# A change to a kernel

A Trainium2 kernel in Tile. Each change is traced through the code before it is run; then its result is given, and at the end why.

## The inputs

From the reference program:

~~~python
kernel_name = 'mk_cond_resid_d1_seqx_r4_d36b50'
def setup_inputs(seed: int=0):
    np.random.seed(seed)
    _w = jnp.asarray
    def _rec_inputs():
        import jax
        import jax.numpy as jnp
        _rk = jax.random.key(seed)
        x = -0.0005207 + 1.001 * jax.random.normal(jax.random.fold_in(_rk, 1), (8, 512, 256), jnp.float32)
        _lenS = 512 - jax.random.randint(jax.random.fold_in(_rk, 7), (8,), 0, max(1, 512 // 4) + 1, jnp.int32)
        _lenS2 = 512 - jax.random.randint(jax.random.fold_in(_rk, 8), (8,), 0, max(1, 512 // 4) + 1, jnp.int32)
        fside_Bx8_0 = jax.random.uniform(jax.random.fold_in(_rk, 11), (8, 8), jnp.float32, 0.0, 0.556406)
        condB_sharedgateprob = jax.random.uniform(jax.random.fold_in(_rk, 12), (8,), jnp.float32, 0.0, 0.794948)
        return (x, fside_Bx8_0, condB_sharedgateprob)
    x, fside_Bx8_0, condB_sharedgateprob = _rec_inputs()
    def _L0_cond_setup():
        import jax, jax.numpy as jnp
        import numpy as np
        E, B, S, D, F = (8, 2, 256, 256, 1024)
        key = jax.random.key(seed)
        ks = jax.random.split(key, 9)
        sc_d = 1.0 / np.sqrt(D)
        sc_f = 1.0 / np.sqrt(F)
        hidden_states = jax.random.normal(ks[0], (B, S, D), dtype=jnp.float32)
        gating_probs = jax.nn.softmax(jax.random.normal(ks[1], (B, E), dtype=jnp.float32), axis=-1)
        shared_gate_prob = jax.nn.sigmoid(jax.random.normal(ks[2], (B, 1), dtype=jnp.float32))
        Wg = jax.random.normal(ks[3], (E, D, F), dtype=jnp.float32) * sc_d
        Wu = jax.random.normal(ks[4], (E, D, F), dtype=jnp.float32) * sc_d
        Wd = jax.random.normal(ks[5], (E, F, D), dtype=jnp.float32) * sc_f
        Sg = jax.random.normal(ks[6], (D, F), dtype=jnp.float32) * sc_d
        Su = jax.random.normal(ks[7], (D, F), dtype=jnp.float32) * sc_d
        Sd = jax.random.normal(ks[8], (F, D), dtype=jnp.float32) * sc_f
        return {'hidden_states': hidden_states, 'gating_probs': gating_probs, 'shared_gate_prob': shared_gate_prob, 'Wg': Wg, 'Wu': Wu, 'Wd': Wd, 'Sg': Sg, 'Su': Su, 'Sd': Sd}
    _L0_cond_all = _L0_cond_setup()
    _L0_cond_in = {k: v for k, v in _L0_cond_all.items() if k in ('Wg', 'Wu', 'Wd', 'Sg', 'Su', 'Sd')}
    del _L0_cond_all
    return {'x': x, 'fside_Bx8_0': fside_Bx8_0, 'condB_sharedgateprob': condB_sharedgateprob, 'L0_cond_Wg': _L0_cond_in['Wg'], 'L0_cond_Wu': _L0_cond_in['Wu'], 'L0_cond_Wd': _L0_cond_in['Wd'], 'L0_cond_Sg': _L0_cond_in['Sg'], 'L0_cond_Su': _L0_cond_in['Su'], 'L0_cond_Sd': _L0_cond_in['Sd']}
~~~

## The kernel

This version passes the check below.

~~~python
from contextlib import ExitStack
import concourse.bass as bass
import concourse.tile as tile
from concourse import mybir
from concourse.bass import ts
from concourse.masks import make_identity
from concourse._compat import with_exitstack
F32 = mybir.dt.float32
AF = mybir.ActivationFunctionType
ALU = mybir.AluOpType
PSUM = bass.MemoryType.PSUM
@with_exitstack
def kernel_body(
    ctx: ExitStack,
    tc: tile.TileContext,
    x: bass.AP,
    gates: bass.AP,
    shared_gate: bass.AP,
    Wg: bass.AP,
    Wu: bass.AP,
    Wd: bass.AP,
    Sg: bass.AP,
    Su: bass.AP,
    Sd: bass.AP,
    out: bass.AP,
):
    nc = tc.nc
    B, S, D = x.shape
    E, _, F = Wg.shape
    P = 128
    HS = S // 2
    NT = S // P
    NE = E + 1
    NR = 4
    NH = B // NR
    C8 = (0.0, 0.5, -0.5, 1.0, -1.0, 2.0, -2.0, 4.0)
    CD = (0.0, 1.0, -1.0, 2.0)
    const = ctx.enter_context(tc.tile_pool(name="const", bufs=1))
    wpool = ctx.enter_context(tc.tile_pool(name="w", bufs=5))
    upool = ctx.enter_context(tc.tile_pool(name="u", bufs=4))
    fpool = ctx.enter_context(tc.tile_pool(name="wf", bufs=4))
    xpool = ctx.enter_context(tc.tile_pool(name="x4", bufs=4))
    vpool = ctx.enter_context(tc.tile_pool(name="v", bufs=3))
    pdpool = ctx.enter_context(tc.tile_pool(name="pd", bufs=4))
    hpool = ctx.enter_context(tc.tile_pool(name="h", bufs=5))
    sumpool = ctx.enter_context(tc.tile_pool(name="sum", bufs=9))
    tpool = ctx.enter_context(tc.tile_pool(name="t", bufs=1))
    apool = ctx.enter_context(tc.tile_pool(name="ap", bufs=1))
    vspool = ctx.enter_context(tc.tile_pool(name="vs", bufs=5))
    spool = ctx.enter_context(tc.tile_pool(name="s", bufs=3))
    dpool = ctx.enter_context(tc.tile_pool(name="d", bufs=5))
    udpool = ctx.enter_context(tc.tile_pool(name="ud", bufs=2))
    iopool = ctx.enter_context(tc.tile_pool(name="io", bufs=2))
    dram = ctx.enter_context(
        tc.tile_pool(name="dram", bufs=1, space=bass.MemoryType.DRAM)
    )
    ps_g = ctx.enter_context(tc.tile_pool(name="ps_g", bufs=3, space=PSUM))
    ps_o = ctx.enter_context(tc.tile_pool(name="ps_o", bufs=1, space=PSUM))
    ps_s = ctx.enter_context(tc.tile_pool(name="ps_s", bufs=1, space=PSUM))
    ident = const.tile([P, P], F32, name="ident")
    make_identity(nc, ident)
    gp = nc.gpsimd
    ve = nc.vector
    paced = [False]
    def behind_in_order(ins, name):
        tc.add_manual_dep(
            ins.ins, name,
            mybir.DependencyInfo(
                mybir.DependencyClass.NoSync, mybir.DependencyReason.DATA
            ),
        )
    def transfer(to, at):
        ins = nc.sync.dma_start(to, at)
        if paced[0]:
            traced = reversed(nc.cur_bb.bb.instructions)
            product = next(i for i in traced if i.engine == mybir.EngineType.PE)
            behind_in_order(ins, product.name)
    def mm(to, w, b, start):
        nc.tensor.matmul(to, w, b, start=start, stop=True, skip_group_check=True)
    def weights(e):
        return (Wg[e], Wu[e], Wd[e]) if e < E else (Sg, Su, Sd)
    coef = const.tile([P, NE, B], F32, name="coef")
    gt = const.tile([P, B, E], F32, name="gt")
    sgt = const.tile([P, B], F32, name="sgt")
    def load_gates():
        nc.scalar.dma_start(
            gt.rearrange("p b e -> p (b e)"),
            gates.rearrange("b e -> (b e)").partition_broadcast(P),
        )
        nc.scalar.dma_start(sgt, shared_gate.partition_broadcast(P))
    def make_coef():
        rest = const.tile([P, B], F32, name="rest")
        gp.tensor_scalar(rest, sgt, -1.0, 1.0, ALU.mult, ALU.add)
        for e in range(E):
            gp.tensor_tensor(coef[:, e, :], gt[:, :, e], rest, ALU.mult)
        gp.tensor_copy(coef[:, E, :], sgt)
    def new_po(name):
        return ps_o.tile([P, S], F32, tag="po", name=name)
    def new_stage(name):
        return ps_s.tile([P, S], F32, tag="st", name=name)
    def new_g(m, name):
        return ps_g.tile([P, S], F32, tag=f"g{m}", name=name)
    def touch_banks():
        banks = [
            pool.tile([P, S], F32, tag=tag, name=f"touch{tag}{k}")
            for pool, tag, n in (
                (ps_g, "g0", 3), (ps_g, "g1", 3), (ps_o, "po", 1), (ps_s, "st", 1)
            )
            for k in range(n)
        ]
        zero = spool.tile([P, 2 * S], mybir.dt.bfloat16, tag="sg", name="zero")[:, :S]
        ve.memset(zero, 0.0)
        warm = const.tile([P, 1], F32, name="warm")
        nc.scalar.activation(warm, ident[:, 0:1], AF.Silu)
        for bank in banks:
            nc.tensor.matmul(bank, zero[:, 0:P], zero, start=True, stop=True)
    hub_dram, form_dram = {}, {}
    hub = {}
    def dram_tile(name, shape):
        return dram.tile(shape, F32, tag=name, name=name)
    def first_rows(rows):
        for b in range(NR):
            pool = xpool if b < 2 else iopool
            xv = hub[b] = pool.tile(
                [P, 2, S], F32, tag="x4" if b < 2 else "io", name=f"xv{b}_0"
            )
            for k in (1, 0):
                pt = (new_po if k else new_stage)(f"ptx{b}_{k}")
                at = pt.rearrange("d (l t h) -> d t h l", l=4, h=32)
                for t in range(NT):
                    nc.tensor.transpose(at[:, t], rows[b][:, t, ts(k, P)], ident)
                if k == 1:
                    nc.scalar.copy(xv[:, 1], pt)
                    continue
                for s in range(2):
                    c = C8[2 * b + s]
                    if c == 0.0:
                        ve.tensor_copy(xv[:, 0, ts(s, HS)], pt[:, ts(s, HS)])
                    else:
                        ve.scalar_tensor_tensor(
                            xv[:, 0, ts(s, HS)], xv[:, 1, ts(s, HS)], -c,
                            pt[:, ts(s, HS)], ALU.mult, ALU.add,
                        )
            to = hub_dram[0, b] = dram_tile(f"xd0_{b}", [P, 2, S])
            transfer(to, xv)
            yield
    class Unit:
        pass
    units = []
    for h in range(NH):
        for e in range(NE):
            u = Unit()
            u.n, u.h, u.e = len(units), h, e
            u.opens, u.closes = e == 0, e == NE - 1
            u.name = f"{h}_{e}"
            u.WR, u.WD, u.Pt, u.Dt, u.rows, u.cols, u.HB, u.X = ({} for _ in range(8))
            u.UD, u.V, u.S = {}, {}, {}
            units.append(u)
    def half(t, s):
        return t[:, ts(s, HS)]
    def load_weights(u, b):
        t = u.WR[b] = wpool.tile([P, 2, 2, 2, P], F32, tag="w", name=f"w{u.name}_{b}")
        for m in range(2):
            transfer(
                t[:, m].rearrange("p k j f -> p k (j f)"),
                weights(u.e)[m][:, ts(b, 2 * P)].rearrange("(k p) f -> p k f", p=P),
            )
    def make_at(u, b):
        t = u.WR[b]
        first = 1 if C8[2 * b] == 0.0 else 0
        st = new_stage(f"at{u.name}_{b}").rearrange("p (m j f) -> p m j f", m=2, j=2)
        for j in range(first, 2):
            nc.scalar.mul(st[:, :, j], t[:, :, 0, j], C8[2 * b + j])
        ve.tensor_tensor(
            t[:, :, 1, first:], st[:, :, first:], t[:, :, 1, first:], ALU.add
        )
    def load_d(u, b):
        t = u.WD[b] = dpool.tile([P, 2, D], F32, tag="wd", name=f"wd{u.name}_{b}")
        transfer(
            t,
            weights(u.e)[2][2 * b * P : (2 * b + 2) * P].rearrange("(c p) d -> p c d", p=P),
        )
        if CD[b] != 0.0:
            ve.scalar_tensor_tensor(
                t[:, :, P:], t[:, :, :P], CD[b], t[:, :, P:], ALU.mult, ALU.add
            )
    def form_d(u, b, b2):
        made = u.UD[b, b2] = udpool.tile(
            [P, 2, 3, P], F32, tag="ud", name=f"ud{u.name}_{b}{b2}"
        )
        U = made[:, :, 0]
        gp.tensor_tensor(U, u.WD[b][:, :, P:], u.WD[b2][:, :, P:], ALU.subtract)
        d = CD[b] - CD[b2]
        if d != 1.0:
            gp.tensor_scalar(U, U, 1.0 / d, 0.0, ALU.mult, ALU.add)
        for r, row in enumerate((b, b2)):
            gp.tensor_tensor(made[:, :, 1 + r], U, u.WD[row][:, :, :P], ALU.subtract)
    accs = [{} for _ in range(NH)]
    def tile_of(h, key):
        accs[h][key] = apool.tile(
            [P, S], F32, tag=f"acc{key[0]}{key[1]}", name=f"acc{key[0]}{key[1]}_{h}"
        )
        return accs[h][key]
    def put(h, key, bank, s):
        acc = accs[h]
        if key not in acc:
            if s == 1.0:
                nc.scalar.copy(tile_of(h, key), bank)
            else:
                nc.scalar.mul(tile_of(h, key), bank, s)
        elif s == 1.0:
            ve.tensor_add(acc[key], bank, acc[key])
        elif s == -1.0:
            ve.tensor_sub(acc[key], acc[key], bank)
        else:
            ve.scalar_tensor_tensor(acc[key], bank, s, acc[key], ALU.mult, ALU.add)
    class Task:
        def __init__(self, u, kind, b, b2=None, k=None):
            self.u, self.kind, self.b, self.b2, self.k = u, kind, b, b2, k
            self.name = f"{kind}{b}{'' if b2 is None else b2}{'' if k is None else k}_{u.name}"
            self.bank, self.other = {}, {}
            if kind == "C":
                self.i, self.js = 2 * b + k, (2 * b2, 2 * b2 + 1)
                self.key = b, b2, k
            elif kind == "S":
                self.i, self.js = 2 * b, (2 * b + 1,)
                self.key = b, b, 0
            self.w = P * len(self.js) if kind != "H" else 0
        def load(self):
            u = self.u
            if self.kind == "H":
                if u.n:
                    t = self.xv = xpool.tile([P, 2, S], F32, tag="x4", name=f"xv{self.name}")
                    transfer(t, hub_dram[u.h, self.b])
                else:
                    self.xv = hub[self.b]
                return
            n = len(self.js)
            self.v = vpool.tile([P, n, HS], F32, tag="v", name=f"v{self.name}")
            self.vb = xpool.tile([P, 2, n, HS], F32, tag="x4", name=f"vb{self.name}")
            if (u.h, self.key) in form_dram:
                at = form_dram[u.h, self.key]
                transfer(self.v, at[:, 0])
                transfer(self.vb, at[:, 1:3])
                return
            xi, xj = hub[self.b], hub[self.js[0] // 2]
            si = self.i % 2
            vi, Bi = half(xi[:, 0], si), half(xi[:, 1], si)
            if n == 2:
                ve.tensor_tensor(
                    self.v, vi.unsqueeze(1).to_broadcast([P, 2, HS]),
                    xj[:, 0].rearrange("p (j s) -> p j s", j=2), ALU.subtract,
                )
            else:
                ve.tensor_tensor(self.v[:, 0], vi, half(xj[:, 0], 1), ALU.subtract)
            for q, j in enumerate(self.js):
                d = C8[self.i] - C8[j]
                ve.scalar_tensor_tensor(
                    self.vb[:, 0, q], half(xj[:, 1], j % 2), d, self.v[:, q],
                    ALU.mult, ALU.add,
                )
                ve.scalar_tensor_tensor(
                    self.vb[:, 1, q], Bi, -d, self.v[:, q], ALU.mult, ALU.subtract
                )
            at = form_dram[u.h, self.key] = dram_tile(
                f"xf{u.h}_{''.join(map(str, self.key))}", [P, 3, n, HS]
            )
            transfer(at[:, 0], self.v)
            transfer(at[:, 1:3], self.vb)
        def form_u(self):
            u, n = self.u, len(self.js)
            at_i = u.WR[self.b][:, :, 1, self.i % 2]
            t = self.U = upool.tile([P, 2, n, P], F32, tag="u", name=f"u{self.name}")
            st = new_stage(f"su{self.name}").rearrange("p (q m f) -> p m q f", m=2, q=2)
            for q, j in enumerate(self.js):
                d = C8[self.i] - C8[j]
                if d == 1.0:
                    nc.scalar.copy(st[:, :, q], at_i)
                else:
                    nc.scalar.mul(st[:, :, q], at_i, 1.0 / d)
            for q, j in enumerate(self.js):
                d = C8[self.i] - C8[j]
                at_j = u.WR[j // 2][:, :, 1, j % 2]
                ve.scalar_tensor_tensor(
                    t[:, :, q], at_j, -1.0 / d, st[:, :, q], ALU.mult, ALU.add
                )
        def form_w(self, r):
            u, n = self.u, len(self.js)
            if n == 1:
                if r == 0:
                    t = self.Ws = fpool.tile([P, 2, 2, P], F32, tag="wf", name=f"w{self.name}")
                    gp.tensor_tensor(
                        t, self.U.to_broadcast([P, 2, 2, P]),
                        u.WR[self.b][:, :, 0], ALU.subtract,
                    )
                    self.W = t[:, :, 0:1], t[:, :, 1:2]
                return
            if r == 0:
                self.W = []
            t = fpool.tile([P, 2, 2, P], F32, tag="wf", name=f"w{self.name}_{r}")
            a_i = u.WR[self.b][:, :, 0, self.i % 2].unsqueeze(2).to_broadcast([P, 2, 2, P])
            gp.tensor_tensor(
                t, self.U, a_i if r == 0 else u.WR[self.b2][:, :, 0], ALU.subtract
            )
            self.W.append(t)
        def seed(self, m):
            if self.kind == "H":
                return
            u = self.u
            if self.kind == "S":
                if m == 0:
                    return
                bank = self.bank[0] = new_g(1, f"b{self.name}")
                p = u.Pt[self.b]
                bank = bank.rearrange("p (m s) -> p m s", m=2)
                nc.scalar.copy(bank, p[:, :, HS:])
                ve.tensor_sub(bank, bank, p[:, :, :HS])
                return
            bank = self.bank[m] = new_g(m, f"b{self.name}_{m}")
            nc.scalar.copy(bank, u.Pt[self.b2][:, m])
            pi = u.Pt[self.b][:, m, ts(self.k, HS)]
            bank = bank.rearrange("p (j s) -> p j s", j=2)
            ve.tensor_sub(bank, bank, pi.unsqueeze(1).to_broadcast([P, 2, HS]))
        def stage1(self, m):
            u = self.u
            if self.kind == "H":
                t, xv = u.WR[self.b], self.xv
                bank = self.bank[m] = new_g(m, f"b{self.name}_{m}")
                for j in range(2):
                    mm(half(bank, j), t[:, m, 0, j], half(xv[:, 0], j), j == 0)
                if m == 0:
                    u.Pt[self.b] = pdpool.tile([P, 2, S], F32, tag="P", name=f"P{self.name}")
                    u.Dt[self.b] = pdpool.tile([P, 2, S], F32, tag="D", name=f"D{self.name}")
                nc.scalar.copy(u.Pt[self.b][:, m], bank)
            elif self.kind == "S":
                if m:
                    return
                bank = self.bank[0]
                for n in range(2):
                    mm(half(bank, n), self.U[:, n, 0], self.v[:, 0], False)
            else:
                bank = self.bank[m]
                for q in range(2):
                    mm(half(bank, q), self.U[:, m, q], self.v[:, q], False)
        def take(self, m):
            if self.kind == "C":
                other = self.other[m] = new_g(m, f"o{self.name}_{m}")
                ve.tensor_sub(other, self.u.Dt[self.b2][:, m], self.bank[m])
            elif self.kind == "S" and m:
                bank, other = self.bank[0], self.other[0]
                ve.tensor_sub(
                    other.rearrange("p (m s) -> p m s", m=2),
                    self.u.Dt[self.b][:, :, HS:],
                    bank.rearrange("p (m s) -> p m s", m=2),
                )
        def silu(self, bank):
            s = spool.tile([P, S], F32, tag="sg", name=f"sg{self.name}_{nc.next_id() if False else len(sgs)}")
            sgs.append(0)
            nc.scalar.activation(s, bank, AF.Silu)
            return s
        def feature(self, to, s, row, bank):
            b = NR * self.u.h + row
            ve.scalar_tensor_tensor(
                to, s, coef[:, self.u.e, b : b + 1], bank, ALU.mult, ALU.mult
            )
        def stage2(self, m, r):
            u, b, b2 = self.u, self.b, self.b2
            if self.kind == "H":
                if r:
                    return
                t, xv, bank = u.WR[b], self.xv, self.bank[m]
                for j in range(2):
                    mm(half(bank, j), t[:, m, 1, j], half(xv[:, 1], j), False)
                if m == 0:
                    self.sg = self.silu(bank)
                else:
                    R = u.rows[b] = sumpool.tile([P, 2, S], F32, tag="sum", name=f"r{b}_{u.name}")
                    diag = R.rearrange("p e (h s) -> p (e h) s", h=2)[:, 0:4:3]
                    self.feature(
                        diag, self.sg.rearrange("p (h s) -> p h s", h=2), b,
                        bank.rearrange("p (h s) -> p h s", h=2),
                    )
                nc.scalar.copy(u.Dt[b][:, m], bank)
            elif self.kind == "S":
                if m == 0:
                    return
                bank = self.other[0] if r == 0 else self.bank[0]
                for n in range(2):
                    mm(half(bank, n), self.W[r][:, n, 0], self.vb[:, r, 0], False)
                if r == 1:
                    as2 = bank.rearrange("p (m s) -> p m s", m=2)
                    ve.tensor_add(as2, as2, u.Dt[b][:, :, :HS])
                s = spool.tile([P, S], F32, tag="sg", name=f"sg{self.name}_{r}")[:, :HS]
                nc.scalar.activation(s, half(bank, 0), AF.Silu)
                R = u.rows[b]
                self.feature(half(R[:, r], 1 - r), s, b, half(bank, 1))
            else:
                bank = self.other[m] if r == 0 else self.bank[m]
                for q in range(2):
                    mm(half(bank, q), self.W[r][:, m, q], self.vb[:, r, q], False)
                if r == 1:
                    as2 = bank.rearrange("p (j s) -> p j s", j=2)
                    ve.tensor_add(
                        as2, as2,
                        u.Dt[b][:, m, ts(self.k, HS)].unsqueeze(1).to_broadcast([P, 2, HS]),
                    )
                if m == 0:
                    s = spool.tile([P, S], F32, tag="sg", name=f"sg{self.name}_{r}")
                    nc.scalar.activation(s, bank, AF.Silu)
                    self.other["s", r] = s
                    return
                s = self.other["s", r]
                for key in ((b, b2), (b2, b)):
                    if key not in u.HB:
                        u.HB[key] = hpool.tile(
                            [P, 2, S], F32, tag="h", name=f"h{key[0]}{key[1]}_{u.name}"
                        )
                if r == 0:
                    self.feature(u.HB[b, b2][:, self.k], s, b2, bank)
                else:
                    self.feature(
                        u.HB[b2, b][:, :, ts(self.k, HS)],
                        s.rearrange("p (j s) -> p j s", j=2), b,
                        bank.rearrange("p (j s) -> p j s", j=2),
                    )
        def finish(self):
            u, b, b2 = self.u, self.b, self.b2
            if self.kind != "C" or self.k == 0:
                return
            t = u.X[b, b2] = tpool.tile([P, 2, S], F32, tag="t", name=f"X{b}{b2}_{u.name}")
            for q in range(2):
                st = new_stage(f"sx{b}{b2}{q}_{u.name}")
                nc.scalar.copy(st, u.HB[b2, b][:, q])
                ve.tensor_sub(t[:, q], st, u.HB[b, b2][:, q])
            for what in (("c", b2, (b, b2)), ("c", b, (b2, b)), ("r", b, (b, b2)), ("r", b2, (b2, b))):
                sums.append((u, *what))
    sgs = []
    sums = []
    def add_sum():
        u, which, n, at = sums.pop(0)
        if which == "r":
            gp.tensor_tensor(u.rows[n], u.rows[n], u.HB[at], ALU.add)
            return
        first = n not in u.cols
        if first:
            u.cols[n] = sumpool.tile([P, 2, S], F32, tag="sum", name=f"c{n}_{u.name}")
        gp.tensor_tensor(
            u.cols[n], u.rows[n] if first else u.cols[n], u.HB[at], ALU.add
        )
    def flush_sums(u, n):
        while any(w is u and k == n for w, _, k, _ in sums):
            add_sum()
    kept = {}
    def keep(u, key):
        kept[u.h, key] = dram_tile(f"kept{u.h}{key[0]}{key[1]}", [P, S])
        transfer(kept[u.h, key], accs[u.h][key])
    def carried_dram(u, name, b, b2):
        key = u.h, (name, b, b2)
        if key not in kept:
            kept[key] = dram_tile(f"k{u.h}{name}{b}{b2}", [P, S])
        return kept[key]
    def load_carried(u, name, b, b2):
        t = u.V[name, b, b2] = vspool.tile(
            [P, S], F32, tag="vs", name=f"{name}{b}{b2}_{u.name}"
        )
        if not u.opens:
            transfer(t, carried_dram(u, name, b, b2))
    late = []
    def close_late():
        while late:
            V, b, b2 = late.pop(0)
            acc = accs[-1]
            gp.tensor_tensor(acc["b", b2], acc["b", b2], V, ALU.subtract)
            gp.tensor_tensor(acc["b", b], acc["b", b], V, ALU.add)
    def last(u):
        return u.closes and u.h + 1 == NH
    def pair(u, b, b2):
        d = CD[b] - CD[b2]
        bank = {}
        def fill(name):
            bank[name] = new_po(f"{name}{b}{b2}_{u.name}")
            if not u.opens:
                nc.scalar.copy(bank[name], u.V[name, b, b2])
        def products(name, form, at):
            o, t = bank[name], u.V[name, b, b2]
            for n in range(2):
                mm(o, u.UD[b, b2][:, n, form], at()[:, n], u.opens and n == 0)
            if not last(u):
                nc.scalar.copy(t, o)
                transfer(carried_dram(u, name, b, b2), t)
            elif name == "R":
                put(u.h, ("B", b2), o, d)
                nc.scalar.copy(t, o)
            elif name == "S":
                put(u.h, ("B", b), o, -d)
                ve.tensor_sub(u.V["R", b, b2], u.V["R", b, b2], o)
            else:
                ve.tensor_add(u.V["R", b, b2], o, u.V["R", b, b2])
                late.append((u.V["R", b, b2], b, b2))
        groups = (
            ("R", 1, lambda: u.HB[b, b2]), ("S", 2, lambda: u.HB[b2, b]),
            ("T", 0, lambda: u.X[b, b2]),
        )
        return [
            (lambda n=n: fill(n), lambda n=n, f=f, at=at: products(n, f, at))
            for n, f, at in groups
        ]
    def row_sums(u, b):
        key, acc, bank = ("b", b), accs[u.h], {}
        def fill():
            close_late()
            flush_sums(u, b)
            bank["p"] = new_po(f"p{b}_{u.name}")
            bank["full"] = key in acc
            if bank["full"]:
                nc.scalar.copy(bank["p"], acc[key])
        def first():
            po, full = bank["p"], bank["full"]
            for n in range(2):
                mm(po, u.WD[b][:, n, :P], u.rows[b][:, n], not full and n == 0)
            nc.scalar.copy(acc[key] if full else tile_of(u.h, key), po)
            if u.closes and not last(u):
                keep(u, key)
        def second():
            po, full = bank["q"], bank["fullB"]
            for n in range(2):
                mm(po, u.WD[b][:, n, P:], u.cols[b][:, n], not full and n == 0)
            key = "B", b
            nc.scalar.copy(acc[key] if full else tile_of(u.h, key), po)
            if u.closes and not last(u):
                keep(u, ("B", b))
        def fill_q():
            key = "B", b
            bank["q"] = new_po(f"q{b}_{u.name}")
            bank["fullB"] = key in acc
            if key in acc:
                nc.scalar.copy(bank["q"], acc[key])
        return [(fill, first), (fill_q, second)]
    def squares(a, b, q):
        return a[b].rearrange("s (k q d) -> q s k d", k=2, d=32)[q]
    def load_turned(to, b):
        at = x[b].rearrange("(c r t) d -> r t c d", r=32, t=NT)
        for k in (1, 0):
            for q in range(4):
                yield transfer(
                    to[:, k].rearrange("p (t c d) -> p t c d", t=NT, d=32)[ts(q, 32)],
                    at[:, :, :, ts(4 * k + q, 32)],
                )
    def io_tile(name):
        return iopool.tile([P, 2, S], F32, tag="io", name=name)
    def prepare(h):
        for b in range(NR):
            to = hub_dram[h, b] = dram_tile(f"xd{h}_{b}", [P, 2, S])
            rows, both = io_tile(f"xin{b}_{h}"), io_tile(f"xt{b}_{h}")
            yield from load_turned(rows, NR * h + b)
            yield
            yield
            for k in (1, 0):
                ve.transpose(both[:, k], rows[:, k])
                yield
            for s in range(2):
                c = C8[2 * b + s]
                if c != 0.0:
                    ve.scalar_tensor_tensor(
                        both[:, 0, ts(s, HS)], both[:, 1, ts(s, HS)], -c,
                        both[:, 0, ts(s, HS)], ALU.mult, ALU.add,
                    )
                yield
            transfer(to, both)
            yield
        for b in range(NR):
            t = io_tile(f"sf{b}_{h}")
            transfer(t, hub_dram[h, b])
            yield
            yield
            d = C8[2 * b] - C8[2 * b + 1]
            v = t[:, 0, 0:HS]
            gp.tensor_tensor(v, v, t[:, 0, HS:], ALU.subtract)
            nc.scalar.mul(t[:, 1, HS:], t[:, 1, HS:], d)
            nc.scalar.mul(t[:, 1, :HS], t[:, 1, :HS], -d)
            yield
            gp.tensor_tensor(t[:, 1, HS:], t[:, 1, HS:], v, ALU.add)
            gp.tensor_tensor(t[:, 1, :HS], t[:, 1, :HS], v, ALU.subtract)
            yield
            to = form_dram[h, (b, b, 0)] = dram_tile(f"xf{h}_{b}{b}0", [P, 3, 1, HS])
            for n, at in enumerate((v, t[:, 1, HS:], t[:, 1, :HS])):
                transfer(to[:, n, 0], at)
            yield
        for b, b2 in PAIRS:
            for k in range(2):
                i, js = 2 * b + k, (2 * b2, 2 * b2 + 1)
                ti, tj = io_tile(f"fi{b}{b2}{k}_{h}"), io_tile(f"fj{b}{b2}{k}_{h}")
                transfer(tj, hub_dram[h, b2])
                for n in range(2):
                    transfer(
                        ti[:, :, ts(n, HS)], hub_dram[h, b][:, :, ts(k, HS)]
                    )
                yield
                yield
                v = ti[:, 0]
                gp.tensor_tensor(v, v, tj[:, 0], ALU.subtract)
                for q, j in enumerate(js):
                    d = C8[i] - C8[j]
                    nc.scalar.mul(half(tj[:, 1], q), half(tj[:, 1], q), d)
                    nc.scalar.mul(half(ti[:, 1], q), half(ti[:, 1], q), -d)
                yield
                gp.tensor_tensor(tj[:, 1], tj[:, 1], v, ALU.add)
                yield
                gp.tensor_tensor(ti[:, 1], ti[:, 1], v, ALU.subtract)
                yield
                to = form_dram[h, (b, b2, k)] = dram_tile(f"xf{h}_{b}{b2}{k}", [P, 3, 2, HS])
                for n, at in enumerate((v, tj[:, 1], ti[:, 1])):
                    transfer(to[:, n], at.rearrange("p (j s) -> p j s", j=2))
                yield
    def close_rows(h):
        for i in range(NR):
            y = io_tile(f"y{i}_{h}")
            for r in range(2):
                transfer(y[:, r], kept[h, ("bB"[r], i)])
            yield
            for b, b2 in PAIRS:
                if i not in (b, b2):
                    continue
                s, d = 1.0 if i == b else -1.0, CD[b] - CD[b2]
                vs = io_tile(f"vs{i}_{b}{b2}_{h}")
                transfer(vs[:, 0], kept[h, ("T", b, b2)])
                transfer(vs[:, 1], kept[h, ("S", b, b2)])
                yield
                yield
                ve.tensor_sub(vs[:, 0], vs[:, 0], vs[:, 1])
                yield
                if i == b:
                    ve.scalar_tensor_tensor(
                        y[:, 1], vs[:, 1], -d, y[:, 1], ALU.mult, ALU.add
                    )
                    yield
                transfer(vs[:, 1], kept[h, ("R", b, b2)])
                yield
                yield
                ve.tensor_add(vs[:, 0], vs[:, 0], vs[:, 1])
                yield
                if i == b2:
                    ve.scalar_tensor_tensor(
                        y[:, 1], vs[:, 1], d, y[:, 1], ALU.mult, ALU.add
                    )
                    yield
                ve.scalar_tensor_tensor(y[:, 0], vs[:, 0], s, y[:, 0], ALU.mult, ALU.add)
                yield
            if CD[i] != 0.0:
                ve.scalar_tensor_tensor(
                    y[:, 1], y[:, 0], -CD[i], y[:, 1], ALU.mult, ALU.add
                )
                yield
            t = io_tile(f"to{i}_{h}")
            for r in range(2):
                ve.transpose(t[:, r], y[:, r])
                yield
            xr = y.rearrange("p a (c d) -> p (a c) d", d=32).rearrange(
                "p (c k) d -> p c k d", k=2
            )
            for q in range(4):
                transfer(xr[ts(q, 32)], squares(x, NR * h + i, q))
                yield
            yield
            for r in range(2):
                gp.tensor_tensor(
                    xr[:, :, r], t[:, r].rearrange("p (c d) -> p c d", d=32), xr[:, :, r],
                    ALU.add,
                )
                yield
            for q in range(4):
                transfer(squares(out, NR * h + i, q), xr[ts(q, 32)])
                yield
    def load_back(b):
        t = hpool.tile([P, NT, D], F32, tag="h", name=f"back{b}")
        transfer(t, x[NR * (NH - 1) + b].rearrange("(p t) d -> p t d", t=NT))
        return t
    def turn_back(b, back):
        acc = accs[-1]
        if CD[b] != 0.0:
            put(NH - 1, ("B", b), acc["b", b], -CD[b])
        for c in range(2):
            bank = new_g(c, f"row{b}_{c}")
            rows = bank.rearrange("p (t d) -> p t d", t=2)
            for n, (t, r) in enumerate(((0, 0), (1, 0), (0, 1), (1, 1))):
                nc.tensor.matmul(
                    rows[:, t, ts(r, P)], acc["bB"[r], b][:, ts(2 * c + t, P)], ident,
                    start=n == 0, stop=True, is_transpose=True, skip_group_check=True,
                )
            ve.tensor_add(back[:, 2 * c : 2 * c + 2], rows, back[:, 2 * c : 2 * c + 2])
            at = out[NR * (NH - 1) + b].rearrange("(p t) d -> p t d", t=NT)
            transfer(at[:, 2 * c : 2 * c + 2], back[:, 2 * c : 2 * c + 2])
        yield
    PAIRS = ((0, 1), (0, 2), (1, 2), (0, 3), (1, 3), (2, 3))
    def unit_tasks(u, nxt):
        for what in "01a H2 01b S2 02a 02b 12a H3 12b S3 03a 03b +H0 13a +S0 13b +H1 23a +S1 23b".split():
            at = u
            if what[0] == "+":
                at, what = nxt, what[1:]
                if at is None:
                    continue
            if what[0] in "HS":
                yield Task(at, what[0], int(what[1]))
            else:
                yield Task(at, "C", int(what[0]), int(what[1]), "ab".index(what[2]))
    tasks = [Task(units[0], k, b) for k, b in (("H", 0), ("H", 1), ("S", 0), ("S", 1))]
    for u in units:
        nxt = units[u.n + 1] if u.n + 1 < len(units) else None
        tasks += unit_tasks(u, nxt)
    place = {t.name: n for n, t in enumerate(tasks)}
    LOAD, FORM = 2, 2
    before, form_at = {}, {}
    def at_step(n, what):
        before.setdefault(max(n, 0), []).append(what)
    for n, t in enumerate(tasks):
        u = t.u
        if t.kind == "H":
            at_step(n - 6, lambda u=u, t=t: load_weights(u, t.b))
            at_step(n - 3, lambda u=u, t=t: make_at(u, t.b))
        at_step(n - LOAD, t.load)
        if t.kind != "H":
            form_at.setdefault(max(n - FORM, 0), []).append(t.form_u)
            at_step(n, lambda t=t: t.form_w(0))
            at_step(n, lambda t=t: t.form_w(1))
    DOWN = {
        4: "01", 5: "01", 6: "01", 8: "02", 9: "02 02", 10: "12", 11: "12", 12: "12",
        13: "03", 14: "03", 15: "03", 16: "r0 r0", 17: "13", 18: "13 13", 19: "r1", 20: "r1 23",
        21: "23 23", 23: "r2 r2", 27: "r3 r3",
    }
    FORM_D = {(0, 1): 2, (0, 2): 6, (1, 2): 8, (0, 3): 11, (1, 3): 15, (2, 3): 18}
    LOAD_D = (-5, -3, 1, 4)
    down_at = {}
    for u in units:
        base = place[f"C010_{u.name}"]
        streams = {}
        for what in ("r0", "r1", "r2", "r3", "01", "02", "12", "03", "13", "23"):
            streams[what] = (
                row_sums(u, int(what[1])) if what[0] == "r"
                else pair(u, int(what[0]), int(what[1]))
            )
        for n, groups in DOWN.items():
            for w in groups.split():
                down_at.setdefault(base + n, []).append(streams[w].pop(0))
                if w[0] != "r":
                    name = "TSR"[len(streams[w])]
                    at_step(
                        base + n - 2,
                        lambda u=u, name=name, w=w: load_carried(u, name, int(w[0]), int(w[1])),
                    )
        for (b, b2), n in FORM_D.items():
            at_step(base + n, lambda u=u, b=b, b2=b2: form_d(u, b, b2))
        for b, n in enumerate(LOAD_D):
            at_step(base + n, lambda u=u, b=b: load_d(u, b))
    HAND = {mybir.EngineType.PE, mybir.EngineType.Pool}
    by_hand = ExitStack()
    by_hand.enter_context(tc.manual_schedule(engines=HAND))
    touch_banks()
    load_gates()
    rows = []
    for b in range(NR):
        t = hpool.tile([P, NT, D], F32, tag="h", name=f"xin{b}")
        transfer(t, x[b].rearrange("(p t) d -> p t d", t=NT))
        rows.append(t)
    for _ in first_rows(rows):
        pass
    make_coef()
    aside = [prepare(1), close_rows(0)]
    for n in range(max(max(down_at), len(tasks)) + 1):
        nxt = tasks[n] if n < len(tasks) else None
        cur = tasks[n - 1] if 0 < n <= len(tasks) else None
        u = (cur or nxt or tasks[-1]).u
        for what in before.pop(n, ()):
            what()
        if n == 4:
            paced[0] = True
        ahead = tasks[n + 1] if n + 1 < len(tasks) else None
        for fill, _ in down_at.get(n, ()):
            if fill:
                fill()
        for m in range(2):
            if nxt:
                nxt.stage1(m)
            if cur:
                cur.stage2(m, 0)
            for _, g in down_at.get(n, ())[m : m + 1]:
                g()
            if m and nxt and nxt.kind == "S":
                nxt.other[0] = new_g(1, f"o{nxt.name}")
            if m and ahead:
                ahead.seed(1)
            if cur:
                cur.stage2(m, 1)
            if nxt:
                nxt.take(m)
            if ahead and m == 0:
                ahead.seed(0)
            if m == 0:
                for form in form_at.pop(n, ()):
                    form()
            if sums:
                add_sum()
            if u.n >= 1:
                side = aside[0] if u.h == 0 else aside[1] if u.n > NE else None
                if side is not None:
                    next(side, None)
        if cur:
            cur.finish()
        if u.closes and u.h + 1 < NH and cur and cur.name.startswith("C23"):
            for _ in aside[0]:
                pass
    for _ in aside[1]:
        pass
    close_late()
    backs = [load_back(b) for b in range(NR)]
    for b in range(NR):
        for _ in turn_back(b, backs[b]):
            pass
    by_hand.close()
_INS = [
    "x",
    "fside_Bx8_0",
    "condB_sharedgateprob",
    "L0_cond_Wg",
    "L0_cond_Wu",
    "L0_cond_Wd",
    "L0_cond_Sg",
    "L0_cond_Su",
    "L0_cond_Sd",
]
_OUTS = [((8, 512, 256), "float32")]
def kernel(**inputs):
    import numpy as _np
    import concourse.bacc as _bacc
    import concourse.tile as _tile
    from concourse import mybir as _mybir
    from concourse.bass_utils import run_bass_kernel_spmd as _run
    nc = _bacc.Bacc("TRN2", target_bir_lowering=False, num_devices=1)
    arrays, args = {}, []
    for name in _INS:
        a = _np.ascontiguousarray(inputs[name])
        arrays[f"in_{name}_dram"] = a
        args.append(nc.dram_tensor(f"in_{name}_dram", a.shape, _mybir.dt.from_np(a.dtype), kind="ExternalInput").ap())
    for i, (shape, dtype) in enumerate(_OUTS):
        dt = _mybir.dt.from_np(_np.dtype(dtype))
        args.append(nc.dram_tensor(f"out_{i}_dram", shape, dt, kind="ExternalOutput").ap())
    with _tile.TileContext(nc) as tc:
        kernel_body(tc, *args)
    r = _run(nc, [arrays], core_ids=[0])
    got = tuple(r.results[0][f"out_{i}_dram"] for i in range(len(_OUTS)))
    return got[0]
~~~

## The check

Each version is built for the chip and then run in the instruction-level simulator with its race detector on. The run must end, and the outputs must be finite and agree with the reference within bounds. A version can fail by a data race, a semaphore race, a deadlock, NaN or inf, wrong values, a read of memory that it has not written, or a refusal by the build. The simulator fills memory that was never written with NaN and refuses most reads of bytes that still belong to an earlier tile. Tile gives a tile its slot at its first write; tiles of one tag take their slots in the order in which the code first writes them, while other ready work may be reordered; a deadlock over slots is found when the kernel is built. The race detector takes semaphore waits and drains, with what follows from them, as order. Queue order serves between TensorE's matmuls and transposes, except in the row-tile case below; on another engine it does not order a compute instruction's write after an earlier compute instruction's read, whatever the distance. It also counts as data races, when nothing orders them, two engines on one PSUM bank and 32-partition quadrant, reads included; two matmuls from different row tiles of one tiling mode into one bank and quadrant; and two Pool instructions in which different Q7 cores both read or both write the same 16 partitions, the cores being counted from each operand's start partition. A wait on an engine's compute instruction covers its earlier compute instructions. Most reads of SBUF or PSUM bytes last written under another tensor's name are refused, padding included.

## Change 1, to the kernel above

~~~diff
--- before.py
+++ after.py
@@ -723,9 +723,9 @@
             at_step(n, lambda t=t: t.form_w(0))
             at_step(n, lambda t=t: t.form_w(1))
     DOWN = {
-        4: "01", 5: "01", 6: "01", 8: "02", 9: "02 02", 10: "12", 11: "12", 12: "12",
-        13: "03", 14: "03", 15: "03", 16: "r0 r0", 17: "13", 18: "13 13", 19: "r1", 20: "r1 23",
-        21: "23 23", 23: "r2 r2", 27: "r3 r3",
+        4: "01", 5: "01", 6: "01", 8: "02", 9: "02", 10: "02 12", 11: "12", 12: "12",
+        13: "03 03", 14: "03", 15: "r0 r0", 17: "13 13", 18: "13", 19: "r1", 20: "r1",
+        21: "23", 22: "23 23", 23: "r2", 24: "r2", 27: "r3", 28: "r3",
     }
     FORM_D = {(0, 1): 2, (0, 2): 6, (1, 2): 8, (0, 3): 11, (1, 3): 15, (2, 3): 18}
     LOAD_D = (-5, -3, 1, 4)
@@ -780,9 +780,17 @@
         for m in range(2):
             if nxt:
                 nxt.stage1(m)
+            groups = down_at.get(n, ())
+            if m == 0 and len(groups) > 2:
+                raise ValueError(groups)
+            groups = [g for _, g in groups[m : m + 1]]
+            if cur and cur.kind == "S" and m:
+                for g in groups:
+                    g()
+                groups = []
             if cur:
                 cur.stage2(m, 0)
-            for _, g in down_at.get(n, ())[m : m + 1]:
+            for g in groups:
                 g()
             if m and nxt and nxt.kind == "S":
                 nxt.other[0] = new_g(1, f"o{nxt.name}")
~~~

### Trace

1. The hunks in order.
 - Hunk 1 rewrites `DOWN`, the step at which each down-projection group of a unit runs. It touches tag `po` (1 bank), `vs` (5), `ud` (2), `t` (1), `h` (5), `sum` (9), `wd` (5), and the accumulators `acc`.
 - Hunk 2 takes `groups`, raises if a step has over 2, and at `m == 1` with a current S task issues the group before `stage2(1, 0)`. Of the engines in `HAND` it alters the order on PE only.

2. Is a group lost or added? Counts per name: 01 at 4,5,6; 02 at 8,9,10; 12 at 10,11,12; 03 at 13,13,14; 13 at 17,17,18; 23 at 21,22,22. Each has three. r0 is at 15,15; r1 at 19,20; r2 at 23,24; r3 at 27,28. Each has two. Bases are 20 apart, so 24 meets the next unit's 4 (r2 second, R01) and 28 meets its 8 (r3 second, R02). Both hold exactly two; 21, 22, 23 and 27 meet no entry at 1, 2, 3 or 7. The raise never fires and the slice `[m : m + 1]` serves all. The loop runs to `max(down_at)`, which includes 28.

3. Are operands ready? Relative indices are 01b 2, 02b 5, 12b 8, 03b 11, 13b 15, 23b 19, and `finish` comes one step later: 3, 6, 9, 12, 16, 20. The R groups are at 4, 8, 10, 13, 17, 21, all later. In the last unit the `+` tasks are absent, so 13b and 23b finish at 14 and 16, earlier still. `form_d` runs at 2, 6, 8, 11, 15, 18, each before its R group. No KeyError and no early read.

4. Tag `t` has one slot. X12 is written at the end of step 9, but T02 now reads X02 at step 10. Does this deadlock? `ve.tensor_sub(t[:, q], st, ...)` for X12 must wait for T02's matmuls, holding the single `st` bank. Before T02, PE has only 03a `stage1(0)`, whose U was formed at step 8 and whose bank was seeded at step 9 before `finish`. T02 also needs UD02 (step 6) and V T02 through `fill`, an ACT copy into `po`. `make_at` for the next H0 is at step 9 before `finish`; in the last unit, `form_u` at step 10 is coded after the m=0 group. Nothing T02 needs sits behind X12. DVE and ACT are not in `HAND`, so ready work passes the blocked write. The other T groups at 6, 12, 14, 18, 22 precede the next X write (6, 12, 16, 20, 23) in ordinary units. In the last unit X23 at 16 waits for T13 at 18, with no further `st` user for T13 to need.

5. Tag `po`: steps with two groups run both fills first. The second fill's copy waits for the first bank's evacuation, which depends on the m=0 products only. PE order is m=0 then m=1, so the wait ends. In an opening unit the first write is the matmul, `u.opens and n == 0` giving start.

6. Tag `ud`, 2 slots: UD02 lives to 10, UD12 8 to 12, UD03 from 11 to 14, UD13 15 to 18, UD23 18 to 22, and the next UD01 from 22. At most two at once; Pool's in-order write at 11 needs only T02 at 10.

7. Tag `wd`, 5 slots: loads fall at -5, -3, 1, 4. The next WD2 at 21 follows r1's second at 20. The next WD3 is coded at the start of 24, and r2's second at 24, m=0, frees WD2. That product needs WD2, cols 2 and the bank, not the new WD3; WD3's first user is form_d at 31. The wait resolves.

8. Tag `sum`, 9 slots: at 13 there are R0-R3, C0-C3 and the next R0, so 9. At 17, R0 and C0 went at 15, leaving 8. At 24, R3, C3, C2, next R0, R1, R2, C1, C0 make 8. At the next 8 the old C3 plus seven new make 8. Fits.
 Tag `h`, 5 slots: allocation pairs at 1, 5, 7, 11, 14, 18 (last unit 13 and 15). HB03 and HB30 go after step 13's products and the sums at 13 and 14; four is the largest count.

9. Tag `vs` in the last unit, where each R tile stays until `close_late`. Loads: T02 and R12 at 8, S12 9, T12 10, R03 and S03 11, T03 12, R13 and S13 15. R01 is freed at 7 by `close_late` in unit `1_7`'s r3 fill, so T12 waits for S02's fill at 9; S03 (with R02, R12, R03, T12 live) waits for S12's fill at 11; T03 waits for T12's fill at 12. R13 and S13 take the slots of S03 and T03; T13, loaded at 16, waits for `close_late` in r0's fill at 15. That Pool work needs only T03's DVE add from 14. Each wait points at work independent of the blocked load. Paced transfers point at the latest PE instruction already traced, so no forward edge arises.

10. Values in the last unit. Could a `put` into ("B", b) fall between `fill_q`'s copy of acc and `second`'s overwrite? r0's is at 15, after S03 at 13. r1's second at 20 is after S13 at 17. r2's second at 24 is after S23 at 22. r3's second at 28 is after R23 at 21. None shares the step. For "b": pairs touching row 0 are closed by 15, row 1 by 19 after T13 at 18, rows 2 and 3 by 23 after T23 at 22. Each `fill` runs `close_late` before copying acc.
 Splitting r2 and r3 leaves `flush_sums(u, b)` in the first fill, which drains both "c" and "r" entries; rows are last enqueued at 12, 16, 20, 20, and in the last unit at 12, 14, 16, 16. The second product reads finished cols.

11. Hunk 2: S is current at steps 4, 10, 15 and 19. The m=1 groups are R01 (at 4, after r2's second), R12 at 10, r0's second at 15, none at 19. They read HB01, HB12 and cols 0 of the older unit, none written by S `stage2` there. S banks are `g1` tiles, the groups use `po`, so no accumulation shares a bank. PE order to one engine needs no cross wait, and evacuations by ACT and DVE keep Tile's tracked dependencies.

12. Handover between halves: `accs[1]` tiles share tags with `accs[0]`; first writes wait for `keep` transfers at 15 to 28 of unit 8, and unit 9 reaches its own r0 at 15, after every r0 to r3 of unit 8 is issued. `close_rows` starts at unit 10, after all `kept` stores are coded, which Tile orders through DRAM tiles.

13. Weighing: the riskiest new access is T02 reading X02 after X12's write is coded. It closes because `t` gets its slot at first write and T02 at step 10, m=0 needs nothing behind that write. Races are covered by tracked dependencies; the value orders in step 10 hold. The forecast is a pass, with residual risk in a slot deadlock at build.

Verdict before the run: it passes the check (chance of passing: 86 in 100).

### Result

The version deadlocked.

~~~text
DeadlockException: Deadlock detected!
Tile q2_0_0_1670 (needed by I-1675, InstMatmult from kernel.py::79) is waiting for a slot of tag 'po' of pool 'ps_o' (bufs=1); all of that tag's slots are held by R01_0_1_1671.
Tile wd0_1_3_1667 (needed by I-1668, InstDMACopy from kernel.py::73) is waiting for a slot of tag 'wd' of pool 'd' (bufs=5); all of that tag's slots are held by wd0_0_2_419, wd0_0_3_578, wd0_1_0_1191, wd0_1_1_1292, wd0_1_2_1493.
Tile bC021_0_1_1_1704 (needed by I-1705, InstTensorCopy from kernel.py::320) is waiting for a slot of tag 'g1' of pool 'ps_g' (bufs=3); all of that tag's slots are held by bC020_0_1_1_1637, bS2_0_1_1593, oS2_0_1_1636.
Tile wC021_0_1_1_1723 (needed by I-1724, InstTensorTensor from kernel.py::302) is waiting for a slot of tag 'wf' of pool 'wf' (bufs=4); all of that tag's slots are held by wC020_0_1_0_1653, wC020_0_1_1_1655, wC021_0_1_0_1721, wS2_0_1_1600.
If the tiles on a line above must be live at the same time, raise bufs= for their tag or give some of them another tag.
  line 854, in kernel: with _tile.TileContext(nc) as tc:
~~~

## Trying a fix

The message's first line is the root: `q2_0_0` waits for the single `po` slot, held by `R01_0_1`. Unit `0_0` starts at 4 below unit `0_1`'s step 24 equivalent: bases are 20 apart, so the new entry `24: "r2"` shares a step with the next unit's `4: "01"`. Both fills run before any product. `q2_0_0` has no accumulator to copy, so its first write is the m=0 matmul; `R01_0_1` is first written by its fill's copy and takes the slot. Its products follow q2's on TensorE. `28: "r3"` against `8: "02"` repeats this, as do units `1_0` and `1_1`. The `wd`, `g1` and `wf` lines follow from stalled queues. Each fill must come after the preceding group's products; doing this in the m loop cures all four and keeps `DOWN`.

~~~diff
--- before.py
+++ after.py
@@ -775,7 +775,4 @@
             paced[0] = True
         ahead = tasks[n + 1] if n + 1 < len(tasks) else None
-        for fill, _ in down_at.get(n, ()):
-            if fill:
-                fill()
         for m in range(2):
             if nxt:
@@ -784,4 +781,6 @@
             if m == 0 and len(groups) > 2:
                 raise ValueError(groups)
+            for fill, _ in groups[m : m + 1]:
+                fill()
             groups = [g for _, g in groups[m : m + 1]]
             if cur and cur.kind == "S" and m:
~~~

The first writes of `po` now follow the order of its products, also where an opening unit meets the next one. Every fill that calls `close_late` and `flush_sums` is the first group of its step, so those sums keep their place on Pool. A second copy already had to wait for the first bank's evacuation. Counts for `h`, `sum`, `ud` and `wd` stay within their slots. The remaining risk is a deadlock over `t` or `vs` that this one hid. Chance of passing: 86 in 100.

The patched version passed the check.

The run confirms that the slot cycle is gone and that the `t` or `vs` deadlock feared in the forecast does not occur; it was not run on a chip. The patch cures the fault and keeps all of `DOWN`. "Each fill must come after" is too wide: where both groups copy, the old order worked. "Unit `0_0` starts at 4 below" should read: its step 24 is unit `0_1`'s step 4.

## Why change 1 failed

The check's own rule decides: a tile gets its slot at its first write, not where `new_po` is called, and PE is in `HAND`, so its traced order stays. Before the change, 21, 23 and 27 met no entry at 1, 3 or 7. The groups sharing a step belonged to one unit, so in an opening unit neither fill copied and both banks were first written in PE order.

On a chip. The build stops while the instructions are being ordered, so no program exists and nothing reaches a chip.

The trace in hindsight. Step 5 failed. It says "the second fill's copy waits for the first bank's evacuation" and then "In an opening unit the first write is the matmul", yet never puts the two together for a step that an opening unit shares with the next one.

Step 2 had already found that 24 meets the next unit's 4. Tracing `if key in acc` for unit 0_0 and `if not u.opens` for unit 0_1 there would have shown which bank is written first.

Step 7 lists "the bank" among the product's needs and closes without testing it, so "The wait resolves" is false there. It also calls `form_d` at 31 WD3's first user, though `load_d` itself reads and rewrites that tile on DVE, since `CD[3]` is 2.0; this plays no part in the deadlock. Step 13 looks for the risk in tag `t` and inherits the error. The patched version bears out steps 4 and 9, whose waits do resolve.

To carry over. When a schedule change lets two groups compete for a tag without slots for both, list each tile's first write, with conditional fills taken as skipped or run for that group's unit. Compare that order with the hand-kept PE order: the tile that takes the slot must not need, for its release, work queued behind the other tile's first write.
